# A change to a kernel

A Trainium2 kernel in raw Bass. Each change is traced through the code before it is run; then its result is given, and at the end why.

## The inputs

From the reference program:

~~~python
kernel_name = 'mk_conv_preact_d4_conv_nchw128_4a3cc7'
~~~

The reference program's inputs, by name, type and shape:

~~~text
x: float32 [8, 128, 64, 64]
L0_conv_conv_w: float32 [64, 64, 3, 3]
L0_conv_conv_b: float32 [64]
L0_conv_expand_w: float32 [64, 128]
L0_conv_concat_w: float32 [128, 64]
L0_conv_concat_b: float32 [64]
L0_conv_ln_g: float32 [64]
L0_conv_ln_b: float32 [64]
L0_conv_in_w: float32 [64, 256]
L0_conv_in_b: float32 [256]
L0_conv_conv1d_w: float32 [3, 128]
L0_conv_conv1d_b: float32 [128]
L0_conv_xproj_w: float32 [128, 36]
L0_conv_dt_w: float32 [4, 128]
L0_conv_dt_b: float32 [128]
L0_conv_A_log: float32 [128, 16]
L0_conv_D_ssm: float32 [128]
L0_conv_out_w: float32 [128, 64]
L0_conv_out_b: float32 [64]
L1_conv_w_down: float32 [128, 128, 9]
L1_conv_w_up: float32 [128, 128, 9]
L1_conv_w_right: float32 [128, 128, 9]
L1_conv_w_left: float32 [128, 128, 9]
L2_conv_w1: float32 [128, 128, 5, 1]
L2_conv_w3: float32 [128, 1, 3, 1]
L2_conv_w4: float32 [128, 3, 1, 8]
L3_conv_offset_w: float32 [27, 128, 3, 3]
L3_conv_offset_b: float32 [27]
L3_conv_dcn_w: float32 [128, 128, 3, 3]
L3_conv_dcn_b: float32 [128]
L3_conv_gamma: float32 [128]
L3_conv_beta: float32 [128]
~~~

## The kernel

This version passes the check below. Parts that the changes do not touch are left out, as marked.

~~~python
from contextlib import ExitStack
import concourse.bass as bass
import numpy as np
from concourse import mybir
F32 = mybir.dt.float32
F32R = mybir.dt.float32r
U32 = mybir.dt.uint32
ALU = mybir.AluOpType
ACT = mybir.ActivationFunctionType
AX_X = mybir.AxisListType.X
P = 128
B, H, W = 8, 64, 64
HW = H * W
CH = 512
NCH = HW // CH
ROWS = CH // W
HALF = 64
NS = 16
PADH, PADW = 3, 2
HP, WP = H + 2 * PADH, W + 2 * PADW
# ... lines 21 to 24 left out
def after(eng, sem, k, lag=0):
    eng.wait_ge(sem, k + (1 + CREDIT - lag))
def apart(eng, passed):
    eng.sem_inc(passed, 1)
def host_constants():
# ... lines 30 to 38 left out
    small = np.concatenate([ident, group_mean, mean64, centre, pick], axis=1)
# ... lines 40 to 45 left out
    return small, base.reshape(P, -1)
def group_norm_scales(nc, ctx_outer, G):
    with ExitStack() as ctx:
        tag = G.tag
        mv = ctx.enter_context(nc.sbuf_tensor(f"gn_mv{tag}", [P, B, 2], F32))
        moments = ctx.enter_context(nc.sbuf_tensor(f"gn_moments{tag}", [P, 2, B], F32))
        mean = ctx.enter_context(nc.sbuf_tensor(f"gn_mean{tag}", [P, 2, B], F32))
        var = ctx.enter_context(nc.sbuf_tensor(f"gn_var{tag}", [P, B], F32))
        ps = ctx.enter_context(nc.psum_tensor(f"gn_ps{tag}", [P, 2, B], F32))
# ... lines 55 to 57 left out
        with nc.Block() as block:
            @block.vector
            def _(dve):
                for b in range(B):
                    nc.vector.bn_aggr(mv[:, b, :], G.stats[:, b, :, :].rearrange("p c s -> p (c s)")).then_inc(s_step, 1)
                dve.wait_ge(s_step, S + B)
                nc.vector.tensor_copy(moments[:, 0, :], mv[:, :, 0]).then_inc(s_step, 1)
                nc.vector.tensor_tensor(var[:], mv[:, :, 0], mv[:, :, 0], ALU.mult).then_inc(s_step, 1)
                dve.wait_ge(s_step, S + B + 2)
                nc.vector.tensor_tensor(moments[:, 1, :], mv[:, :, 1], var[:], ALU.add).then_inc(s_step, 1)
                dve.wait_ge(s_ps, done + 1)
                nc.vector.tensor_copy(mean[:], ps[:]).then_inc(s_step, 1)
                dve.wait_ge(s_step, S + B + 4)
                nc.vector.tensor_tensor(var[:], mean[:, 0, :], mean[:, 0, :], ALU.mult).then_inc(s_step, 1)
                dve.wait_ge(s_step, S + B + 5)
                nc.vector.tensor_tensor(mean[:, 1, :], mean[:, 1, :], var[:], ALU.subtract).then_inc(s_step, 1)
                dve.wait_ge(s_std, done + 1)
                nc.vector.reciprocal(G.rstd[:], mv[:, :, 0]).then_inc(s_step, 1)
                dve.wait_ge(s_step, S + B + 7)
                nc.vector.scalar_tensor_tensor(G.shift[:], mean[:, 0, :], -1.0, G.rstd[:], ALU.mult, ALU.mult).then_inc(s_step, 1)
                dve.wait_ge(s_step, S + B + 8)
            @block.tensor
            def _(pe):
                pe.wait_ge(s_step, S + B + 3)
                nc.tensor.matmul(ps[:].rearrange("p a b -> p (a b)"), G.group_mean, moments[:].rearrange("p a b -> p (a b)"),
                                 start=True, stop=True).then_inc(s_ps, 1)
            @block.scalar
# ... lines 85 to 109 stand in the diff
    ON_POOL = (1, 2, 4, 5, 7)
    with ExitStack() as ctx:
        def sb(name, shape, dt=F32):
            return ctx.enter_context(nc.sbuf_tensor(name, shape, dt))
        def sem(name):
            return ctx.enter_context(nc.semaphore(name))
# ... lines 116 to 122 left out
        zero = sb("prop_zero", [P, NI, PAD])
        x1 = sb("prop_x1", [P, NB, HW])
        ps = [ctx.enter_context(nc.psum_tensor(f"prop_ps{s}", [P, 2, NI, W], F32)) for s in range(NG)]
        sums = [sb("prop_sum", [P, NI, W])] * NG
        s_zero, s_edge = sem("p_zero"), sem("p_edges_zero")
# ... lines 128 to 137 left out
        XV = G.X[:].rearrange("p b (h w) -> p b h w", h=H)
# ... lines 139 to 147 left out
        with nc.Block() as block:
            @block.sync
            def _(sp):
                sp.dma_start(raw[:], G.d[names[0]]).then_inc(s_raw, 16)
                for b in range(NB):
                    sp.dma_start(x1[:, b, :], x1_dram[:, b * HW:(b + 1) * HW]).then_inc(s_x1[b], 16)
                weights2.load(sp)
                for d in range(1, 4):
                    sp.wait_ge(s_wlo, d)
                    sp.dma_start(raw[:], G.d[names[d]]).then_inc(s_raw, 16)
                for b in range(NB, B):
                    who, n = adder(b - NB)
                    sp.wait_ge(s_add[who], n)
                    sp.dma_start(x1[:, b % NB, :], x1_dram[:, b * HW:(b + 1) * HW]).then_inc(s_x1[b % NB], 16)
            @block.gpsimd
            def _(pool):
                pool.memset(zero[:].rearrange("p a b -> p (a b)"), 0.0).then_inc(s_zero, 1)
                for d in range(4):
                    pool.wait_ge(s_whi, d + 1)
                    pool.tensor_tensor(w_lo[:, d % 2, :], raw[:], w_hi[:, d % 2, :].bitcast(F32), ALU.subtract).then_inc(s_wlo, 1)
                weights2.make(pool)
                for b in ON_POOL:
                    pool.wait_ge(s_new[b // NI], 4 * LINES)
                    pool.wait_ge(s_hi[b // NI], 4 * H)
                    pool.wait_ge(s_lo[b // NI], 4 * H)
                    pool.wait_ge(s_x1[b % NB], 16 * (b // NB + 1))
                    pool.tensor_tensor(G.X[:, b, :], G.X[:, b, :], x1[:, b % NB, :], ALU.add).then_inc(s_add[1], 1)
            @block.scalar
            def _(act):
                act.wait_ge(s_zero, 1)
                for line_part in hi + lo:
                    for side in (0, PAD + W):
                        act.activation(line_part[:, :, side:side + PAD], zero[:], ACT.Copy).then_inc(s_edge, 1)
# ... lines 181 to 189 left out
                for d in range(4):
                    for s in range(NG):
                        if d == 0:
                            for b in (NI * s, NI * s + 1):
                                act.activation(G.X[:, b, :], G.X[:, b, :], ACT.Identity, bias=G.shift[:, b:b + 1],
                                               scale=G.rstd[:, b:b + 1]).then_inc(s_norm[s], 1)
# ... lines 196 to 206 left out
            @block.tensor
            def _(pe):
                pe.wait_ge(s_edge, 8)
                for d in range(4):
                    pe.wait_ge(s_wlo, d + 1)
                    with pe.Fori(1, H) as t:
                        for s in range(NG):
                            pe.wait_ge(s_hi[s], t + H * d)
                            for k in range(TAPS):
                                pe.matmul(ps[s][:, 1, :, :], w_lo[:, d % 2, k * P:(k + 1) * P], hi[s][:, :, k:k + W],
                                          start=(k == 0), stop=False, skip_group_check=True)
                            pe.wait_ge(s_lo[s], t + H * d)
                            for k in range(TAPS):
                                mm = pe.matmul(ps[s][:], w_hi[:, d % 2, k * P:(k + 1) * P], parts[s][:, :, :, k:k + W],
                                               start=False, stop=(k == TAPS - 1), skip_group_check=True)
                            mm.then_inc(s_conv[s], 1)
            @block.vector
            def _(dve):
# ... lines 225 to 228 left out
                for d in range(4):
                    for s in range(NG):
                        if d == 0:
                            for b in (NI * s + 2, NI * s + 3):
                                dve.tensor_scalar(G.X[:, b, :], G.X[:, b, :], G.rstd[:, b:b + 1], G.shift[:, b:b + 1],
# ... lines 234 to 247 left out
                for b in range(B):
                    who, n = adder(b)
                    if not who:
                        dve.wait_ge(s_x1[b % NB], 16 * (b // NB + 1))
                        dve.tensor_tensor(G.X[:, b, :], G.X[:, b, :], x1[:, b % NB, :], ALU.add).then_inc(s_add[0], 1)
                    dve.wait_ge(s_add[who], n)
                    for c in range(NCH):
                        dve.bn_stats(G.stats[:, b, c, :], G.X[:, b, c * CH:(c + 1) * CH]).then_inc(s_stat, 1)
                dve.wait_ge(s_stat, B * NCH)
class Layer2Weights:
    def __init__(self, nc, G, outer, ctx):
        def sb(where, name, shape):
            return where.enter_context(nc.sbuf_tensor(name, shape, F32))
        self.G = G
        G.w7, G.edge, G.w4 = sb(outer, "l2_w7", [P, K7, P]), sb(outer, "l2_edge", [P, 4, P]), sb(outer, "l2_w4", [P, GT, P])
        self.w1, self.w3 = sb(ctx, "l2_w1", [P, K1, P]), sb(ctx, "l2_w3", [P, K3, P])
        self.w4g, self.tmp = sb(ctx, "l2_w4g", [P, GT, 8]), sb(ctx, "l2_tmp", [P, P])
        self.landed = ctx.enter_context(nc.semaphore("c_weights_landed"))
        self.made = ctx.enter_context(nc.semaphore("c_weights_made"))
    def load(self, sp):
        d = self.G.d
        sp.dma_start(self.w1[:], d["l2_w1"]).then_inc(self.landed, 16)
        sp.dma_start(self.w3[:].rearrange("p a o -> p (a o)"), d["l2_w3"].to_broadcast([P, K3 * P])).then_inc(self.landed, 16)
        sp.dma_start(self.w4g[:], d["l2_w4"]).then_inc(self.landed, 16)
    def make(self, pool):
        w7, edge, w4, w1, w3, tmp = self.G.w7, self.G.edge, self.G.w4, self.w1, self.w3, self.tmp
        pool.wait_ge(self.landed, 48)
        n = 0
        def done(ins):
            nonlocal n
            n += 1
            ins.then_inc(self.made, 1)
            pool.wait_ge(self.made, n)
# ... lines 281 to 288 left out
                    first = False
        for e, (a, b1) in enumerate([(0, 3), (0, 4), (2, 0), (2, 1)]):
            done(pool.tensor_tensor(tmp[:], w1[:, b1, :], w3[:, a, :], ALU.mult))
            done(pool.tensor_scalar(edge[:, e, :], tmp[:], -1.0, None, ALU.mult))
# ... lines 293 to 299 stand in the diff
        expand = sb("w_expand", [P, HALF])
        concat = sb("w_concat", [P, HALF])
        folded = sb("w_folded", [P, P])
        in_raw = sb("w_in_raw", [P, 2 * P])
        cols = sb("w_cols", [P, 16])
        xproj = sb("w_xproj", [P, 36])
        inw = sb("w_inw", [P, P])
        c1row = sb("w_c1row", [P, 3 * P])
# ... lines 308 to 314 stand in the diff
            @block.gpsimd
            def _(pool):
                for t in (T.pairs, T.low, T.direct, folded, in_raw, cols, T.bc, T.out, T.fin_b, T.dt_b):
                    flat = t[:] if len(t.shape) == 2 else t[:].rearrange("p a b -> p (a b)")
                    pool.memset(flat, 0.0).then_inc(s_zero, 1)
# ... lines 320 to 327 stand in the diff
                         (out_b[0:HALF, :], "out_b"), (d_ssm, "D_ssm"), (c1w, "conv1d_w"), (T.conv1d_b[:], "conv1d_b"),
                         (xproj[:], "xproj_w"), (xdt[:], "xproj_dtT"), (dtw[:], "dt_w"), (T.dt_b[:], "dt_b"),
                         (T.A[:], "A_log"), (T.out[:, 0:HALF], "out_w"), (T.in_b[:], "in_b"),
                         (T.fin_b[HALF:P, :], "conv_b"), (T.fin_b[0:HALF, :], "concat_b")]
                for dst, name in loads:
                    sp.dma_start(dst, G.d[name]).then_inc(s_ld, 16)
                sp.dma_start(T.pairs[HALF:P, :, HALF:P], G.d["conv_w"][:, 0:3, :]).then_inc(s_ld, 16)
                sp.dma_start(T.pairs[0:HALF, :, HALF:P], G.d["conv_w"][:, 3:6, :]).then_inc(s_ld, 16)
                for k in range(2):
# ... lines 337 to 346 stand in the diff
                pe.wait_ge(s_ld, 1000)
                pe.matmul(ps[0:HALF, 0, 0:HALF], concat[:], expand[:], start=True, stop=True).then_inc(s_mm, 1)
                pe.matmul(ps[0:HALF, 4, 0:HALF], expand[:], concat[:], start=True, stop=True).then_inc(s_mm, 1)
                pe.wait_ge(s_v, 2)
                pe.matmul(ps[:, 0, :], folded[:], G.centre, start=True, stop=True).then_inc(s_mm, 1)
                pe.matmul(ps[:, 4, 0:1], G.centre, concat_b, start=True, stop=True).then_inc(s_mm, 1)
                pe.wait_ge(s_v, 4)
                pe.matmul(ps[:, 0, :], xdt[:], dtw[:], start=True, stop=True).then_inc(s_mm, 1)
                for h in range(2):
                    pe.matmul(ps[:, 4, h:h + 1], in_raw[:, h * P:(h + 1) * P], ln_b, start=True, stop=True).then_inc(s_mm, 1)
            @block.scalar
            def _(act):
                act.wait_ge(s_ld, 1000)
# ... lines 360 to 365 stand in the diff
                dve.tensor_copy(T.direct[0:HALF, 0:HALF], ps[0:HALF, 4, 0:HALF]).then_inc(s_v, 1)
                dve.wait_ge(s_mm, 4)
                dve.tensor_copy(T.centred[:], ps[:, 0, :]).then_inc(s_v, 1)
                dve.tensor_copy(T.centred_b[:], ps[:, 4, 0:1]).then_inc(s_v, 1)
                dve.wait_ge(s_mm, 7)
                dve.tensor_copy(T.dt[:], ps[:, 0, :]).then_inc(s_v, 1)
                dve.tensor_tensor(T.in_b[:], T.in_b[:], ps[:, 4, 0:2], ALU.add).then_inc(s_v, 1)
                dve.tensor_scalar(inw[:], in_raw[:, 0:P], ln_g, None, ALU.mult).then_inc(s_v, 1)
                dve.tensor_scalar(T.inz[:], in_raw[:, P:2 * P], ln_g, None, ALU.mult).then_inc(s_v, 1)
                dve.wait_ge(s_v, 7)
                dve.scalar_tensor_tensor(T.scan_b[:, 0:1], c1w[:, 2:3], T.in_b[:, 0:1], T.conv1d_b[:], ALU.mult, ALU.add).then_inc(s_v, 1)
                dve.wait_ge(s_v, 9)
                dve.scalar_tensor_tensor(T.scan_b[:, 1:2], c1w[:, 1:2], T.in_b[:, 0:1], T.scan_b[:, 0:1], ALU.mult, ALU.add).then_inc(s_v, 1)
                dve.wait_ge(s_v, 10)
                dve.scalar_tensor_tensor(T.scan_b[:, 2:3], c1w[:, 0:1], T.in_b[:, 0:1], T.scan_b[:, 1:2], ALU.mult, ALU.add).then_inc(s_v, 1)
                for k in range(3):
                    dve.tensor_tensor(T.scan_in[:, k, :], inw[:], c1row[:, k * P:(k + 1) * P], ALU.mult).then_inc(s_v, 1)
                dve.tensor_scalar(T.D[:], d_ssm, 1.0, None, ALU.mult).then_inc(s_v, 1)
                for k in range(2):
                    dve.tensor_copy(T.bc[:, 32 * k:32 * k + NS], xproj[:, 4:4 + NS]).then_inc(s_v, 1)
                dve.tensor_copy(T.bc[:, HALF:HALF + NS], xproj[:, 4 + NS:4 + 2 * NS]).then_inc(s_v, 1)
                dve.tensor_copy(T.pick[:], G.pick).then_inc(s_v, 1)
                dve.tensor_tensor(T.fin_b[0:HALF, :], T.fin_b[0:HALF, :], out_b[0:HALF, :], ALU.add).then_inc(s_v, 1)
# ... lines 389 to 394 stand in the diff
    NB = 4
    LEAD = 3
    KEEP = 2
    with ExitStack() as ctx:
        def sb(name, shape, dt=F32):
            return ctx.enter_context(nc.sbuf_tensor(name, shape, dt))
        class T:
            pass
        T.pairs, T.low = sb("m_pairs", [P, 3, P]), sb("m_low", [P, 2, P])
        T.direct, T.centred, T.dt, T.bc, T.out = (sb(f"m_{n}", [P, P]) for n in ("direct", "centred", "dt", "bc", "out"))
        T.inz = sb("m_inz", [P, P])
        T.scan_in = sb("m_scan_in", [P, 3, P])
        T.pick = sb("m_pick", [P, 32], F32R)
        T.A = sb("m_A", [P, NS])
        T.in_b = sb("m_in_b", [P, 2])
        T.scan_b = sb("m_scan_b", [P, 3])
        T.scale_hw, T.shift_hw = sb("m_scale_hw", [P, B]), sb("m_shift_hw", [P, B])
# ... lines 412 to 418 stand in the diff
        xnc = sb("m_xnc", [P, 4, CH])
        tc = sb("m_tc", [P, CH])
        sq = sb("m_sq", [P, CH])
        un = sb("m_un", [P, 2, 2 + CH])
# ... lines 423 to 426 left out
        res = sb("m_res", [P, 2, CH])
        xc = sb("m_xc", [P, 2, CH])
        dt = sb("m_dtv", [P, 2, CH])
        dtx = sb("m_dtx", [P, 2, CH])
# ... lines 431 to 436 stand in the diff
        dA, hc, h, Cb = slots(2, NDA), slots(3, NHC), slots(4, NS), slots(6, NS)
        pf = [ctx.enter_context(nc.psum_tensor(f"m_pf{i}", [P, CH], F32)) for i in range(2)]
        pB = ctx.enter_context(nc.psum_tensor("m_pB", [P, NB, CH], F32))
        pY = ctx.enter_context(nc.psum_tensor("m_pY", [P, CH], F32))
        pO = ctx.enter_context(nc.psum_tensor("m_pO", [P, CH], F32))
# ... lines 442 to 445 left out
        def sem(name):
            q = ctx.enter_context(nc.semaphore("m_" + name))
            credited.append(q)
            return q
        s.p1, s.sq, s.var, s.lnv, s.rstd, s.u = (sem(n) for n in ("p1", "sq", "var", "lnv", "rstd", "u"))
        s.halo, s.z, s.sz, s.cv, s.xc = (sem(n) for n in ("halo", "z", "sz", "cv", "xc"))
        s.dtp, s.bc, s.xb, s.abs, s.e, s.ln, s.blo = (sem(n) for n in ("dtp", "bc", "xb", "abs", "e", "ln", "blo"))
        s.one, s.r1, s.r2, s.r3, s.dt, s.dtx = (sem(n) for n in ("one_plus", "rest1", "rest2", "rest3", "dt", "dtx"))
        s.dterm, s.y, s.out, s.fin, s.add = (sem(n) for n in ("dterm", "y", "out", "fin", "add"))
        s.st = ctx.enter_context(nc.semaphore("m_stats"))
        s.B, s.dA, s.U, s.S, s.HC, s.sum = (sem(n) for n in ("B", "dA", "U", "S", "HC", "sum"))
        s.norm, s.xn, s.c_out = sem("norm"), sem("xn"), sem("c_out")
        s.border = sem("border")
        s.c_stored = sem("c_stored")
        s.C = [ctx.enter_context(nc.semaphore(f"m_C_landed{q}")) for q in range(4)]
        s.xa = [ctx.enter_context(nc.semaphore(f"m_xa_landed{i}")) for i in range(2)]
        s.xbl = [ctx.enter_context(nc.semaphore(f"m_xb_landed{i}")) for i in range(2)]
        s.res = [ctx.enter_context(nc.semaphore(f"m_res_landed{i}")) for i in range(2)]
        s.stored = ctx.enter_context(nc.semaphore("m_stored"))
        s.passed = ctx.enter_context(nc.semaphore("m_waits_passed"))
# ... lines 466 to 475 left out
        def front_pe(g, b, c, what):
            pe, par = nc.tensor, c % 2
            if what == "centre":
                after(pe, s.norm, g)
                after(pe, s.c_out, g, 1)
                pe.matmul(pf[0][:], T.centred[:], xnc[:, c % 4, :], start=True, stop=True).then_inc(s.p1, 1)
            if what == "variance":
                after(pe, s.sq, g)
                after(pe, s.xb, g, 1)
# ... lines 485 to 505 left out
        def front_act(g, b, c, what):
            act, par = nc.scalar, c % 2
            if what == "norm":
# ... lines 509 to 511 left out
                def tokens(part, first, last):
                    return act.activation(xnc[part, c % 4, first:last], xa[part, par, first:last], ACT.Identity,
                                          bias=G.shift[part, bass.ds(b, 1)], scale=G.rstd[part, bass.ds(b, 1)])
                if c == NCH - 1:
                    act.activation(xnc[HALF:P, c % 4, CH - W:CH], T.zero[HALF:P, 0:W], ACT.Copy)
# ... lines 517 to 520 left out
            if what == "halo":
                after(act, s.u, g, 1)
                after(act, s.cv, g, 2)
                act.activation(un[:, par, 0:2], T.zero[:, 0:2] if c == 0 else un[:, 1 - par, CH:CH + 2],
                               ACT.Copy).then_inc(s.halo, 1)
            if what == "pad":
# ... lines 527 to 529 left out
                def rows(part, first, last):
                    return act.activation(xn[part, par, first:last, 1:1 + W], xb[part, par, first:last, :], ACT.Identity,
                                          bias=T.shift_hw[part, bass.ds(b, 1)], scale=T.scale_hw[part, bass.ds(b, 1)])
                if c == 0:
                    act.activation(xn[HALF:P, par, 0, :], T.zero[HALF:P, :], ACT.Copy)
                    rows(slice(0, HALF), 0, ROWS)
                    rows(slice(HALF, P), 1, ROWS + 2).then_inc(s.xn, 1)
                elif c == NCH - 1:
                    act.activation(xn[HALF:P, par, ROWS + 1, :], T.zero[HALF:P, :], ACT.Copy)
                    rows(slice(0, P), 0, ROWS + 1).then_inc(s.xn, 1)
                else:
                    rows(slice(0, P), 0, ROWS + 2).then_inc(s.xn, 1)
# ... lines 542 to 546 left out
            if what == "deviation":
                after(act, s.var, g)
                act.activation(sq[:], pf[1][:], ACT.Ln, bias=G.eps5[:, 0:1]).then_inc(s.lnv, 1)
                after(act, s.lnv, g)
                act.activation(sq[:], sq[:], ACT.Exp, scale=-0.5).then_inc(s.rstd, 1)
# ... lines 552 to 564 left out
            if what == "dt argument":
# ... lines 566 to 569 left out
                act.activation(dt[:, par, :], pf[1][:], ACT.Relu, bias=T.dt_b[:, 0:1]).then_inc(s.xb, 1)
                after(act, s.abs, g)
                act.activation(ea[:], ea[:], ACT.Exp, scale=-1.0).then_inc(s.e, 1)
# ... lines 573 to 586 left out
        def front_pool(g, b, c, what):
            pool, par = nc.gpsimd, c % 2
            if what == "normalise":
                after(pool, s.rstd, g)
# ... lines 591 to 606 left out
            if what == "dt":
                after(pool, s.r3, g)
                after(pool, s.xb, g)
# ... lines 610 to 615 left out
        def program(eng, at, chunk, front, finish, before=lambda: None):
# ... lines 617 to 621 left out
            def image(b, last):
# ... lines 623 to 626 left out
                for c in range(NCH):
                    prev = place(c - 1) if c else (b * NCH - 1, b - 1, NCH - 1) if last else None
# ... lines 629 to 638 left out
        with nc.Block() as block:
            @block.sync
            def _(sp):
                def x_centre(g, b, c):
                    after(sp, s.norm, g, 2)
                    apart(sp, s.passed)
                    sp.dma_start(xa[0:HALF, c % 2, :], x_dram[bass.ds(b, 1), 0:HALF, c * CH:(c + 1) * CH]
                                 .rearrange("o p f -> p (o f)")).then_inc(s.xa[c % 2], 16)
                    n = CH - W * (c == NCH - 1)
                    sp.dma_start(xa[HALF:P, c % 2, 0:n], x_dram[bass.ds(b, 1), HALF:P, c * CH + W:c * CH + W + n]
                                 .rearrange("o p f -> p (o f)")).then_inc(s.xa[c % 2], 16)
                def x_hw(g, b, c):
                    after(sp, s.xn, g, 2)
                    top, bottom = int(c == 0), int(c == NCH - 1)
                    first, last = c * ROWS - 1 + top, (c + 1) * ROWS + 1 - bottom
                    apart(sp, s.passed)
                    sp.dma_start(xb[HALF:P, c % 2, top:ROWS + 2 - bottom, :].rearrange("p h w -> p (h w)"),
                                 x_dram[bass.ds(b, 1), HALF:P, first * W:last * W]
                                 .rearrange("o p f -> p (o f)")).then_inc(s.xbl[c % 2], 16)
                    sp.dma_start(xb[0:HALF, c % 2, 0:ROWS, :].rearrange("p h w -> p (h w)"),
                                 x_dram[bass.ds(b, 1), HALF:P, c * CH:(c + 1) * CH]
                                 .rearrange("o p f -> p (o f)")).then_inc(s.xbl[c % 2], 16)
                def residual(g, b, c):
                    sp.dma_start(res[:, c % 2, :], x_dram[bass.ds(b, 1), :, c * CH:(c + 1) * CH]
# ... lines 663 to 677 left out
                def reload(b):
                    apart(sp, s.passed)
                    sp.dma_start(G.X[:, bass.ds(b, 1), :].rearrange("p o f -> p (o f)"),
                                 x1_dram[:, bass.ds(b * HW, HW)]).then_inc(G.x_landed[b], 16)
                def image(b, first=False, reloading=False, last=False):
# ... lines 683 to 686 left out
                    for c in range(NCH):
# ... lines 688 to 696 left out
                        if reloading and c == 0:
                            sp.wait_ge(s.stored, 16 * g)
                            reload(b - 1)
                        if not (last and c == NCH - 1):
# ... lines 701 to 707 stand in the diff
                    x_hw(c, 0, c)
                spread_C(0, 0)
                image(0, first=True)
# ... lines 711 to 714 left out
                image(B - 1, last=True)
# ... lines 716 to 723 left out
                for b in range(B):
                    sp.wait_ge(G.x_landed[b], 32)
# ... lines 726 to 728 left out
            @block.tensor
            def _(pe):
# ... lines 731 to 745 left out
                def taps(g, c):
                    out = pO[:].rearrange("p (h w) -> p h w", w=W)
                    after(pe, s.fin, g, 1)
                    yield pe.matmul(pO[:], T.direct[:], xnc[:, c % 4, :], start=True, stop=False)
                    after(pe, s.xn, g)
                    for k in range(3):
                        yield pe.matmul(out, T.pairs[:, k, :], xn[:, c % 2, 0:ROWS, k:k + W], start=False, stop=False)
                    for k in range(2):
                        yield pe.matmul(out, T.low[:, k, :], xn[:, c % 2, 2:2 + ROWS, 2 * k:2 * k + W], start=False, stop=False)
                def chunk(g, b, c, prev, parts_ahead):
                    tap = taps(g, c)
                    for n in range(NS):
# ... lines 758 to 767 left out
                        for _ in range(CONV_AT.get(n, 0)):
# ... lines 769 to 771 left out
                    for k in LATE_SUM_AT.values():
                        sum_state(g, k)
                    project_out(g, c)
                pe.matmul(pY[:], G.ident, G.small[:, 0:CH], start=True, stop=True).then_inc(s.border, 1)
# ... lines 776 to 782 stand in the diff
                def result(g, b, c):
                    after(act, s.out, g)
                    after(act, s.add, g, 1)
                    act.activation(fin[:], pO[:], ACT.Relu, bias=T.fin_b[:, 0:1]).then_inc(s.fin, 1)
                def decay(g, n, par):
                    m = NS * g + n
                    if n == 0:
                        after(act, s.dt, g)
                    after(act, s.S, m, NDA)
                    act.activation(dA[:, n % NDA, :], dt[:, par, :], ACT.Exp, scale=T.A[:, n:n + 1]).then_inc(s.dA, 1)
                def chunk(g, b, c, prev, parts_ahead):
                    for n in range(NS):
                        if n < NS - LEAD:
                            decay(g, n + LEAD, c % 2)
                        else:
                            decay(g + 1, n + LEAD - NS, 1 - c % 2)
                        if n == 3:
                            direct_term(g, c)
                        if prev and n == 4:
                            result(*prev)
                        parts_ahead(n)
# ... lines 804 to 812 stand in the diff
                    if n % 4 == 0:
                        pool.wait_ge(s.C[n // 4], 16 * g + 16)
                    after(pool, s.sum, m, NHC)
                    pool.tensor_tensor(hc[:, n % NHC, :], h[:, n, :], Cb[:, n, :], ALU.mult).then_inc(s.HC, 1)
                def result(g, b, c):
                    pool.wait_ge(s.res[c % 2], 8 * g + (16 - 8 * (c % 2)))
                    after(pool, s.fin, g)
                    pool.tensor_tensor(res[:, c % 2, :], res[:, c % 2, :], fin[:], ALU.add).then_inc(s.add, 1)
                def chunk(g, b, c, prev, parts_ahead):
                    for n in range(NS):
                        weigh(g, n)
                        if prev and n == 6:
                            result(*prev)
                        parts_ahead(n)
                program(pool, POOL_AT, chunk, front_pool, result)
            @block.vector
            def _(dve):
# ... lines 830 to 833 left out
                def chunk(g, b, c, prev, parts_ahead):
# ... lines 835 to 841 left out
                    for n in range(NS):
# ... lines 843 to 849 left out
                        dve.tensor_tensor_scan(h[:, n, :], dA[:, n % NDA, :], pB[:, n % NB, :],
                                               T.zero[:, 0:1] if c == 0 else h[:, n, CH - 1:CH],
# ... lines 852 to 854 left out
                def finish(g, b, c):
                    gated(g, c)
                    for i in range(B):
                        dve.wait_ge(G.x_landed[i], 32)
                        for k in range(NCH):
                            dve.bn_stats(G.stats[:, i, k, :], G.X[:, i, k * CH:(k + 1) * CH]).then_inc(s.st, 1)
                program(dve, {}, chunk, None, finish)
                dve.wait_ge(s.st, B * NCH)
def layers2_and_3(nc, G, x3_dram, out):
# ... lines 864 to 896 left out
    with ExitStack() as ctx:
        def sb(name, shape, dt=F32):
            return ctx.enter_context(nc.sbuf_tensor(name, shape, dt))
        def sem(name):
            return ctx.enter_context(nc.semaphore(name))
        table = nc.dram_tensor("corner_table", (2, E, E, 4 * P), F32).ap()
# ... lines 903 to 908 left out
        s_const, s_zero, s_border = sem("d_constants"), sem("d_zeros"), sem("d_border_zeroed")
        with ExitStack() as ctx2:
            def sb2(name, shape, dt=F32):
                return ctx2.enter_context(nc.sbuf_tensor(name, shape, dt))
            def bank(name, shape):
                return ctx2.enter_context(nc.psum_tensor(name, shape, F32))
            xn2 = sb2("l2_xn", [P, 2, ROWS + 2 * PADH, WP])
            gate = sb2("l2_gate", [P, CH])
            zero = sb2("d_zero", [P, PADH * WP])
# ... lines 918 to 922 left out
            xn = sb2("d_xn", [P, 2, ROWS + 2, W + 2])
# ... lines 924 to 964 left out
            s_wnow, s_inow, s_r0, s_st = sem("d_w_now"), sem("d_idx_now"), sem("d_corner0"), sem("d_stats")
# ... lines 966 to 969 left out
            XV = G.X[:].rearrange("p b (h w) -> p b h w", h=H)
            XF = G.X[:].rearrange("p b f -> p (b f)")
            SF = G.stats[:].rearrange("p b c s -> p (b c) s")
            SI = G.stats[:].rearrange("p b c s -> p b (c s)")
# ... lines 974 to 993 left out
            with nc.Block() as block:
                @block.sync
                def _(sp):
# ... lines 997 to 1002 left out
                    sp.wait_ge(s_zero, 5)
# ... lines 1004 to 1012 left out
                    def image(s):
# ... lines 1014 to 1018 left out
                        sp.dma_start(x3_dram[q] if isinstance(q, int) else
                                     x3_dram[bass.ds(q, 1)].rearrange("o p f -> p (o f)"),
                                     G.X[:, q, :]).then_inc(s_x3, 16)
# ... lines 1022 to 1037 left out
                def _(pool):
                    pool.memset(xn2[:].rearrange("p a h w -> p (a h w)"), 0.0).then_inc(s_zero, 1)
                    pool.memset(zero[:], 0.0).then_inc(s_zero, 1)
                    pool.memset(ring[:].rearrange("p r e -> p (r e)"), 0.0).then_inc(s_zero, 1)
                    pool.memset(xn[:].rearrange("p a h w -> p (a h w)"), 0.0).then_inc(s_zero, 1)
                    pool.memset(tb[:], 0.0).then_inc(s_zero, 1)
                    pool.wait_ge(s_zero, 5)
                    flat = table.rearrange("a y x e -> (a y x) e")
# ... lines 1046 to 1068 left out
                def _(act):
                    act.wait_ge(s_zero, 5)
# ... lines 1071 to 1111 left out
                    def prepare(s, n):
                        if s.preparing:
# ... lines 1114 to 1123 left out
                            if n == NORM_AT + 2:
                                after(act, s_gn, GN * q + 8)
                                act.activation(t3[:, 1:2], t3[:, 0:1], ACT.Sqrt, bias=G.eps5[:, 0:1]).then_inc(s_sd, 1)
# ... lines 1127 to 1169 left out
                def _(pe):
# ... lines 1171 to 1268 left out
                def _(dve):
                    def update(q, i):
# ... lines 1271 to 1282 left out
                        dve.bn_stats(SF[:, gL, :], x).then_inc(s_st2, 1)
# ... lines 1284 to 1313 left out
                    def indices(q, i, first, last):
                        gT = NCH * q + i
                        def do(step, make, alone=False):
                            if not first <= step < last:
# ... lines 1318 to 1353 left out
                    def statistics(gG):
                        dve.wait_ge(s_out, gG + (1 + CREDIT))
                        apart(dve, s_passed_dve)
                        dve.bn_stats(SF[:, gG, :], XF[:, bass.ds(CH * gG, CH)]).then_inc(s_st, 1)
                    def sample(s, c, k):
# ... lines 1359 to 1376 left out
                        if k == 3 and not (s.first and c == 0):
                            statistics(gG - 1)
                        if k == 5 and (s.preparing or c + 1 < NCH):
                            next_chunk(*((s.p, c + 1) if c + 1 < NCH else (s.q, 0)))
                    def prepare(s, n):
# ... lines 1382 to 1389 left out
                        if s.ahead(T_INDEX, n):
                            q, (i, steps) = s.ahead(T_INDEX, n)
                            if not s.sampling and (i, steps) == (0, STEPS[0]):
                                dve.wait_ge(s_const, 16 * 7)
                                dve.wait_ge(s_zero, 5)
# ... lines 1395 to 1400 left out
                    passes(dve, image, lambda: next_chunk(0, 0), lambda: statistics(B * NCH - 1))
                    dve.wait_ge(s_st, B * NCH)
# ... lines 1403 to 1405 left out
        scale, shift = sb("b_scale", [P, 1]), sb("b_shift", [P, 1])
# ... lines 1407 to 1411 left out
        with nc.Block() as block:
            @block.vector
            def _(dve):
                dve.bn_aggr(mv[:], G.stats[:].rearrange("p b c s -> p (b c s)")).then_inc(s_step, 1)
                dve.wait_ge(s_std, 1)
                dve.reciprocal(scale[:], std[:]).then_inc(s_step, 1)
                dve.wait_ge(s_step, 2)
                dve.tensor_tensor(scale[:], scale[:], vecs[:, 1:2], ALU.mult).then_inc(s_step, 1)
                dve.wait_ge(s_step, 3)
                dve.tensor_tensor(mv[:, 1:2], mv[:, 0:1], scale[:], ALU.mult).then_inc(s_step, 1)
                dve.wait_ge(s_step, 4)
                dve.tensor_tensor(shift[:], vecs[:, 2:3], mv[:, 1:2], ALU.subtract).then_inc(s_step, 1)
                for n in range(2 * B):
                    b, h = n // 2, n % 2
                    dve.wait_ge(s_z, n + 1)
                    x = G.X[:, b, h * HB:(h + 1) * HB]
                    dve.scalar_tensor_tensor(x, z[:, n % 2, :], 0.1, z[:, n % 2, :], ALU.mult, ALU.max).then_inc(s_y, 1)
                    dve.wait_ge(s_y, n + 1)
                    dve.wait_ge(s_x3[n % 4], 16 * (n // 4 + 1))
                    dve.tensor_tensor(x, x, x3[:, n % 4, :], ALU.add).then_inc(s_sum, 1)
            @block.scalar
            def _(act):
                act.wait_ge(s_step, 1)
                act.activation(std[:], mv[:, 1:2], ACT.Sqrt, bias=G.eps5[:, 0:1]).then_inc(s_std, 1)
                act.wait_ge(s_step, 5)
                for n in range(2 * B):
                    b, h = n // 2, n % 2
                    if n >= 2:
                        act.wait_ge(s_y, n - 1)
                    act.activation(z[:, n % 2, :], G.X[:, b, h * HB:(h + 1) * HB], ACT.Identity,
                                   bias=shift[:, 0:1], scale=scale[:, 0:1]).then_inc(s_z, 1)
            @block.gpsimd
            def _(pool):
                for n in range(2 * B):
                    b, h = n // 2, n % 2
                    if n >= 4:
                        pool.wait_ge(s_sum, n - 3)
                    pool.dma_start(x3[:, n % 4, :], x3_dram[b][:, h * HB:(h + 1) * HB]).then_inc(s_x3[n % 4], 16)
            @block.sync
            def _(sp):
                for n in range(2 * B):
                    b, h = n // 2, n % 2
                    sp.wait_ge(s_sum, n + 1)
                    sp.dma_start(out[b][:, h * HB:(h + 1) * HB], G.X[:, b, h * HB:(h + 1) * HB]).then_inc(s_stored, 16)
                sp.wait_ge(s_stored, 16 * 2 * B)
def build_program(nc, d, out):
    class G:
        pass
    G.d = d
# ... lines 1461 to 1463 left out
    with ExitStack() as ctx:
        def sb(name, shape, dt=F32):
            return ctx.enter_context(nc.sbuf_tensor(name, shape, dt))
        G.X = sb("X", [P, B, HW])
        G.stats = sb("stats", [P, B, NCH, 6])
        G.small = sb("small", [P, 4 * P + 32])
        G.ident = G.small[:, 0:P]
        G.group_mean = G.small[:, P:2 * P]
        G.mean64 = G.small[:, 2 * P:3 * P]
        G.centre = G.small[:, 3 * P:4 * P]
        G.pick = G.small[:, 4 * P:4 * P + 32]
        G.eps5 = sb("eps5", [P, 1])
        G.rstd = sb("rstd", [P, B])
        G.shift = sb("shift", [P, B])
# ... lines 1478 to 1488 stand in the diff
        return np.ascontiguousarray(a)
    small, base = host_constants()
    o = {"x": c(i["x"].reshape(B, P, HW)), "small": small, "base": base}
# ... lines 1492 to 1533 left out
~~~

## The check

Each version is built for the chip and then run in the instruction-level simulator with its race detector on. The run must end, and the outputs must be finite and agree with the reference within bounds. A version can fail by a data race, a semaphore race, a deadlock, NaN or inf, wrong values, a read of memory that it has not written, or a refusal by the build. The simulator fills memory that was never written with NaN and refuses most reads of bytes that still belong to an earlier tile.

## Change 1, to the kernel above

~~~diff
--- before.py
+++ after.py
@@ -85,25 +85,6 @@
             def _(act):
                 act.wait_ge(s_step, S + B + 6)
                 nc.scalar.activation(mv[:, :, 0], mean[:, 1, :], ACT.Sqrt, bias=G.eps5[:, 0:1]).then_inc(s_std, 1)
-def load_image_and_statistics(nc, G, x_dram):
-    with ExitStack() as ctx:
-        s_c = ctx.enter_context(nc.semaphore("constants_landed"))
-        s_st = ctx.enter_context(nc.semaphore("load_stats_done"))
-        with nc.Block() as block:
-            @block.sync
-            def _(sp):
-                sp.dma_start(G.small[:], G.d["small"]).then_inc(s_c, 16)
-                for b in range(B):
-                    sp.dma_start(G.X[:, b, :], x_dram[b]).then_inc(G.x_landed[b], 16)
-                sp.wait_ge(s_c, 16)
-            @block.vector
-            def _(dve):
-                nc.vector.memset(G.eps5[:], 1e-5).then_inc(s_st, 1)
-                for b in range(B):
-                    dve.wait_ge(G.x_landed[b], 16)
-                    for c in range(NCH):
-                        nc.vector.bn_stats(G.stats[:, b, c, :], G.X[:, b, c * CH:(c + 1) * CH]).then_inc(s_st, 1)
-                dve.wait_ge(s_st, 1 + B * NCH)
 def layer1(nc, G, outer, x1_dram):
     NG, NI, PAD, LINES = 2, 4, TAPS // 2, H - 1
     NB = 3
@@ -293,7 +274,7 @@
         for k in range(GT):
             done(pool.tensor_copy(w4[:, k, :].rearrange("p (r g) -> p r g", g=8),
                                   self.w4g[:, k:k + 1, :].to_broadcast([P, P // 8, 8])))
-def layer0_weights(nc, G, T):
+def load_images_and_weights(nc, G, T, x_dram, clear):
     with ExitStack() as ctx:
         def sb(name, shape, dt=F32):
             return ctx.enter_context(nc.sbuf_tensor(name, shape, dt))
@@ -308,7 +289,8 @@
         xdt = sb("w_xdt", [4, P])
         dtw = sb("w_dtw", [4, P])
         ps = ctx.enter_context(nc.psum_tensor("w_ps", [P, 8, P], F32))
-        s_zero, s_ld, s_mm, s_v = [ctx.enter_context(nc.semaphore(f"w0_{n}")) for n in ("zero", "landed", "products", "made")]
+        s_zero, s_ld, s_mm, s_v, s_hw, s_st = [ctx.enter_context(nc.semaphore(f"w0_{n}"))
+                                               for n in ("zero", "landed", "products", "made", "halves_landed", "stats")]
         concat_b, ln_g, ln_b, out_b, d_ssm = (cols[:, k:k + 1] for k in range(5))
         c1w = cols[:, 5:8]
         with nc.Block() as block:
@@ -320,8 +302,14 @@
                 pool.memset(T.one[:], 1.0).then_inc(s_zero, 1)
                 pool.memset(T.minus[:], -1.0).then_inc(s_zero, 1)
                 pool.memset(T.zero[:], 0.0).then_inc(s_zero, 1)
+                for flat in clear:
+                    pool.memset(flat, 0.0).then_inc(s_zero, 1)
+                pool.wait_ge(s_zero, 14 + len(clear))
             @block.sync
             def _(sp):
+                sp.dma_start(G.small[:], G.d["small"]).then_inc(s_ld, 16)
+                for b in range(4):
+                    sp.dma_start(G.X[:, b, :], x_dram[b]).then_inc(G.x_landed[b], 16)
                 sp.wait_ge(s_zero, 13)
                 loads = [(expand[:], "expand_wT"), (concat[:], "concat_w"), (in_raw[0:HALF, :], "in_w"),
                          (concat_b[0:HALF, :], "concat_b"), (ln_g[0:HALF, :], "ln_g"), (ln_b[0:HALF, :], "ln_b"),
@@ -337,10 +325,9 @@
                     sp.dma_start(T.low[HALF:P, k, HALF:P], G.d["conv_w"][:, 6 + 2 * k, :]).then_inc(s_ld, 16)
                 sp.dma_start(T.direct[HALF:P, HALF:P], G.d["conv_w"][:, 7, :]).then_inc(s_ld, 16)
                 sp.dma_start(c1row[:], G.d["conv1d_row"].to_broadcast([P, 3 * P])).then_inc(s_ld, 16)
-                for half in (0, HALF):
-                    sp.dma_start(T.scale_hw[half:half + HALF, :], G.rstd[HALF:P, :]).then_inc(s_ld, 16)
-                    sp.dma_start(T.shift_hw[half:half + HALF, :], G.shift[HALF:P, :]).then_inc(s_ld, 16)
-                sp.wait_ge(s_ld, 16 * (len(loads) + 10))
+                for b in range(4, B):
+                    sp.dma_start(G.X[:, b, :], x_dram[b]).then_inc(G.x_landed[b], 16)
+                sp.wait_ge(s_ld, 16 * (len(loads) + 7))
                 sp.sem_inc(s_ld, 1000)
             @block.tensor
             def _(pe):
@@ -360,6 +347,13 @@
                 act.activation(T.A[:], T.A[:], ACT.Exp).then_inc(s_zero, 1)
             @block.vector
             def _(dve):
+                def statistics(first, last):
+                    for b in range(first, last):
+                        dve.wait_ge(G.x_landed[b], 16)
+                        for c in range(NCH):
+                            nc.vector.bn_stats(G.stats[:, b, c, :], G.X[:, b, c * CH:(c + 1) * CH]).then_inc(s_st, 1)
+                nc.vector.memset(G.eps5[:], 1e-5).then_inc(s_st, 1)
+                statistics(0, 4)
                 dve.wait_ge(s_ld, 1000)
                 dve.wait_ge(s_mm, 2)
                 dve.tensor_copy(folded[0:HALF, 0:HALF], ps[0:HALF, 0, 0:HALF]).then_inc(s_v, 1)
@@ -389,6 +383,16 @@
                 dve.wait_ge(s_zero, 14)
                 dve.tensor_scalar(T.A[:], T.A[:], -1.0, None, ALU.mult).then_inc(s_v, 1)
                 dve.wait_ge(s_v, 21)
+                statistics(4, B)
+                dve.wait_ge(s_st, 1 + B * NCH)
+        group_norm_scales(nc, ctx, G)
+        with nc.Block() as block:
+            @block.sync
+            def _(sp):
+                for half in (0, HALF):
+                    sp.dma_start(T.scale_hw[half:half + HALF, :], G.rstd[HALF:P, :]).then_inc(s_hw, 16)
+                    sp.dma_start(T.shift_hw[half:half + HALF, :], G.shift[HALF:P, :]).then_inc(s_hw, 16)
+                sp.wait_ge(s_hw, 64)
 def layer0(nc, G, x_dram, x1_dram, c_dram):
     NDA = 8
     NHC = 8
@@ -412,7 +416,6 @@
         T.centred_b, T.conv1d_b, T.dt_b, T.fin_b, T.one, T.minus, T.D = (
             sb(f"m_{n}", [P, 1]) for n in ("cb", "c1b", "dtb", "finb", "one", "minus", "D"))
         T.zero = sb("m_zero", [P, W + 2])
-        layer0_weights(nc, G, T)
         xa = sb("m_xa", [P, 2, CH])
         xb = sb("m_xb", [P, 2, ROWS + 2, W])
         xn = sb("m_xn", [P, 2, ROWS + 2, W + 2])
@@ -431,6 +434,8 @@
         sz = sb("m_sz", [P, 4, CH])
         bcf = sb("m_bcf", [P, 2, CH])
         bcs = sb("m_bcs", [P, 2, CH], F32R)
+        load_images_and_weights(nc, G, T, x_dram, (xn[:].rearrange("p a h w -> p (a h w)"), xb[:].rearrange("p a h w -> p (a h w)"),
+                                                   xnc[:].rearrange("p a f -> p (a f)")))
         XF = G.X[:].rearrange("p b f -> p (b f)")
         def slots(first, n):
             return XF[:, first * HW:first * HW + n * CH].rearrange("p (n t) -> p n t", t=CH)
@@ -701,7 +706,6 @@
                             spread_C(g + 1, (c + 1) % NCH)
                 for q in credited:
                     sp.sem_inc(q, CREDIT)
-                after(sp, s.border, 3)
                 for c in range(3):
                     x_centre(c, 0, c)
                 for c in range(2):
@@ -776,7 +780,7 @@
                 program(pe, PE_AT, chunk, front_pe, finish, lambda: [spread_B(0, n, 0) for n in range(3)])
             @block.scalar
             def _(act):
-                after(act, s.border, 3)
+                after(act, s.border, 0)
                 def direct_term(g, c):
                     after(act, s.y, g, 1)
                     act.activation(pY[:], xc[:, c % 2, :], ACT.Copy, scale=T.D[:, 0:1]).then_inc(s.dterm, 1)
@@ -804,9 +808,6 @@
                 program(act, ACT_AT, chunk, front_act, result, lambda: [decay(0, n, 0) for n in range(LEAD)])
             @block.gpsimd
             def _(pool):
-                pool.memset(xn[:].rearrange("p a h w -> p (a h w)"), 0.0).then_inc(s.border, 1)
-                pool.memset(xb[:].rearrange("p a h w -> p (a h w)"), 0.0).then_inc(s.border, 1)
-                pool.memset(xnc[:].rearrange("p a f -> p (a f)"), 0.0).then_inc(s.border, 1)
                 def weigh(g, n):
                     m = NS * g + n
                     after(pool, s.S, m)
@@ -1478,11 +1479,11 @@
         G.gn_sems = [ctx.enter_context(nc.semaphore(n)) for n in ("gn_step", "gn_group_moments", "gn_std")]
         G.gn_done = 0
         G.x_landed = [ctx.enter_context(nc.semaphore(f"x_landed{b}")) for b in range(B)]
-        load_image_and_statistics(nc, G, d["x"])
         for n, stage in (("L0", lambda: layer0(nc, G, d["x"], x1, c_rows)), ("L1", lambda: layer1(nc, G, ctx, x1)),
                          ("L2", lambda: layers2_and_3(nc, G, x3, out))):
             G.tag = n
-            group_norm_scales(nc, ctx, G)
+            if n != "L0":
+                group_norm_scales(nc, ctx, G)
             stage()
 def lay_out(i):
     def c(a):
~~~

### Trace

1. The diff in order.
 - `load_image_and_statistics` is deleted: semaphores `constants_landed` and `load_stats_done`, the loads of `G.small` and `G.X`, the `G.eps5` memset, and the `bn_stats`.
 - `layer0_weights` becomes `load_images_and_weights(nc, G, T, x_dram, clear)`, with new semaphores `s_hw` and `s_st`.
 - Pool: one memset per entry of `clear`, each adding 1 to `s_zero`, then a wait for `14 + len(clear)`.
 - Sync: `G.small` goes onto `s_ld`, images 0 to 3 before the weights and 4 to 7 after; the four `scale_hw`/`shift_hw` copies leave; the final count goes from +10 to +7.
 - Vector: eps memset and `statistics(0, 4)` at the start, `statistics(4, B)` at the end.
 - After the block: `group_norm_scales`, then a block with the four copies on `s_hw`.
 - `layer0`: the call moves below the `bcs` allocation and passes `xn`, `xb`, `xnc`.
 - `s.border`: the sync wait and the three Pool memsets go; the ScalarE wait goes from 3 to 0.
 - `build_program`: the separate load goes, and `group_norm_scales` is skipped there for L0.

2. `s_ld` count. The passing +10 is two `T.pairs` loads, two `T.low`, one `T.direct`, one `c1row`, and four copies. The new list has 2 + 2 + 1 + 1 plus `G.small`, which is 7. The wait `16 * (len(loads) + 7)` therefore needs every DMA in full, as the Trainium skill requires of DMA increments. Images use `G.x_landed[b]`, apart from `s_ld`. Closed.

3. Do the first readers of `G.small` still follow its load? `G.centre` is read by PE after `pe.wait_ge(s_ld, 1000)`, and `G.pick` by VectorE after `dve.wait_ge(s_ld, 1000)`. `sp.sem_inc(s_ld, 1000)` comes after the full count. `G.group_mean` is read in a later block. Closed.

4. Statistics. `statistics(0, 4)` waits `x_landed[b]` at 16 for b = 0, 1, 2, 3, with 8 `bn_stats` each. The sync queue issues those images before its `s_zero` wait, and that wait depends on Pool memsets only, so there is no cycle. `statistics(4, B)` covers b = 4 to 7. The total on `s_st` is 1 + 64, and `dve.wait_ge(s_st, 1 + B * NCH)` asks for 65. `G.stats` and `G.eps5` are therefore written before `group_norm_scales`. Closed.

5. `s_hw`. Two halves by two copies gives 64, which is the awaited value. The sources `G.rstd` and `G.shift` come from the previous block, whose VectorE ends with `dve.wait_ge(s_step, S + B + 8)`. Closed.

6. `s.border`. Before, three Pool memsets and one PE matmul made 4, and `after(..., 3)` waits for 4 + CREDIT. Now only the PE matmul increments, and `after(act, s.border, 0)` waits for 1 + CREDIT. The sync queue's removed wait protected its DMAs into `xa` and `xb` from the memsets. Those memsets now finish at `pool.wait_ge(s_zero, 14 + len(clear))` in an earlier block. Closed.

7. PSUM. `w_ps` is 8 x 128 x 4 = 4096 bytes, two banks, plus one bank for `gn_ps`. The eight layer-0 banks (`pf` 2, `pB` 4, `pY`, `pO`) are allocated after the function returns. No overlap.

8. SBUF. The scratch now coexists with the layer-0 buffers. Its printed shapes sum to 256 + 256 + 512 + 1024 + 64 + 144 + 512 + 1536 + 512 + 512 = 5328 bytes per partition. The printed persistent buffers are `G` about 134852, `T` about 7736, and `xa` to `bcs` 63664, near 206252. With scratch that is near 211580, against about 212992 by the Trainium skill's figure of roughly 208 KiB. The lines that define `fin` and `ea` are left out, so the total cannot be formed. A refusal for space is possible but not shown.

9. `s_zero`, the semaphore whose incrementers changed. First trips: the tuple `(T.pairs, T.low, T.direct, folded, in_raw, cols, T.bc, T.out, T.fin_b, T.dt_b)` gives 10, and `T.one`, `T.minus`, `T.zero` give 13. The `clear` loop then gives 14 (`xn`), 15 (`xb`) and 16 (`xnc`). ScalarE adds one more, from `act.activation(T.A[:], T.A[:], ACT.Exp).then_inc(s_zero, 1)`. The total is 17, so Pool's wait for 17 is right.

10. Sync's `sp.wait_ge(s_zero, 13)`: can ScalarE's increment count there? ScalarE first waits `s_ld >= 1000`, which sync raises only after this wait. Only Pool memsets count, so it closes.

11. VectorE's `dve.wait_ge(s_zero, 14)`: what meets it? In the passing code Pool stopped at 13, so 14 could only mean that the Exp on `T.A` had completed. Now Pool reaches 14 with the `xn` memset and 16 with `xnc`, none of which waits for ScalarE. The value 14 holds with the Exp missing. The wait can be met by Pool's 14th increment alone or by 13 from Pool and one from ScalarE.

12. Does any other wait on VectorE order the Exp before the next line, `dve.tensor_scalar(T.A[:], T.A[:], -1.0, None, ALU.mult)`? VectorE waits on `s_ld`, `s_mm` (PE), `s_v` (its own) and `G.x_landed` (DMA). None carries ScalarE's completion. Both engines are released by the same `s_ld` 1000, and ScalarE then runs one short activation while VectorE does many instructions. In time the Exp probably finishes first, so values would likely be right, yet nothing orders the two. Pool's wait for 17 orders Pool only.

13. The same lines therefore carry two faults: a wait that different increments can meet, and an unordered read and write of `T.A` by ScalarE and VectorE. The wait is executed before the access it was meant to guard, so the semaphore fault is met first.

14. Weighing. The counts on `s_ld`, `s_st`, `s_hw` and `s.border` agree. The space sum is close but rests on unseen lines. The certain fault, on every schedule, is the unraised 14 on `s_zero` after three increments were added from Pool. The forecast is a semaphore race at `dve.wait_ge(s_zero, 14)`, with the data race on `T.A` behind it and a refusal for space as the lesser alternative.

Verdict before the run: it fails with a semaphore race (chance of passing: 5 in 100).

### Result

The version failed with a semaphore race.

~~~text
SemaphoreRace: DVE (I-191) waits for semaphore $111 w0_zero >= 14, which can be met by Pool (I-65) (incremented it to 14) and also by Activation (I-123) (incremented it to 17): on hardware the wait may pass after either.
~~~

## Trying a fix

Steps 9, 11 and 12 found this: DVE (I-191) is the wait for 14, Pool (I-65) the fourteenth memset, and Activation (I-123) the Exp, last to 17 in this run. The wait needs 13 + 3 + 1 = 17, written as `14 + len(clear)`; no subset of the increments reaches that.

~~~diff
--- before.py
+++ after.py
@@ -381,5 +381,5 @@
                 dve.tensor_copy(T.pick[:], G.pick).then_inc(s_v, 1)
                 dve.tensor_tensor(T.fin_b[0:HALF, :], T.fin_b[0:HALF, :], out_b[0:HALF, :], ALU.add).then_inc(s_v, 1)
-                dve.wait_ge(s_zero, 14)
+                dve.wait_ge(s_zero, 14 + len(clear))
                 dve.tensor_scalar(T.A[:], T.A[:], -1.0, None, ALU.mult).then_inc(s_v, 1)
                 dve.wait_ge(s_v, 21)
~~~

At 17 every Pool memset and the Exp must have completed, so the wait has one meaning and orders the Exp before the scaling of `T.A`. Pool and ScalarE do not wait for VectorE there, so no cycle arises. Sync's wait for 13 stays safe, because the Exp follows it. The failing version already built, which settles the space risk. What remains is a later fault in a left-out line that the early stop hid. Chance of passing: 90 in 100.

The patched version passed the check.

The run confirms that 17 on `s_zero` closes the fault; the patched version was not run on a chip. The patch cures it with more order than needed: VectorE now also waits for the `xn`, `xb` and `xnc` memsets before scaling `T.A` and before `statistics(4, B)`, so that overlap is given up. A semaphore raised by the Exp alone would keep it. "no subset of the increments reaches that" should read no smaller subset: all 17 together do.

## Why change 1 failed

The message names two increments that can each meet the wait. For a wait for at least a count on a semaphore whose increments are all 1, as here, an increment that the wait did not count must be ordered after the wait or after the increments that it counted; here the Exp's increment and those of Pool's three added memsets have no order between them. Before the change, Pool's total of 13 protected these lines, since 14 needed the Exp.

On a chip nothing else orders the Exp on `T.A` before VectorE's `tensor_scalar` on `T.A`. The skill overview says engines run in parallel and synchronize only through semaphores, and calls unsynced access a real hazard. The order is lost there too, though ScalarE's head start makes wrong values unlikely (not run).

The trace in hindsight. Steps 9 to 12 decided it.

Step 11 holds for both ways: ScalarE's wait for `s_ld` 1000 puts its increment after Pool's first 13 but not after the three `clear` memsets, so 13 from Pool and one from ScalarE can also make 14. In the run its increment came last.

Step 6 is false in naming `xa`: the memsets cover `xn`, `xb` and `xnc`, so of the two buffers only `xb` needed protection from them.

Step 8's sum rested on left-out lines; the patched version, with the same buffers, passed, so the doubt about space is settled. The second fault of steps 12 and 13, the unordered access to `T.A`, is absent from the patched version: the wait for `14 + len(clear)` includes the Exp's increment and orders it.

To carry over. When increments are added to a semaphore that already exists, recount every wait on it, including those on other engines: a wait whose value used to require one particular engine's increment may now be met without it.
